# A change to a kernel

A Trainium2 kernel in raw Bass. Each change is traced through the code before it is run; then its result is given, and at the end why.

## The inputs

From the reference program:

~~~python
kernel_name = 'mk_decoder_postln_d1_seqx_r4_370b8a'
~~~

The reference program's inputs, by name, type and shape:

~~~text
x: float32 [2, 512, 1024]
ctx_4096: float32 [2, 1024, 1024]
L0_attn_w_q: float32 [1024, 4096]
L0_attn_w_k: float32 [1024, 1024]
L0_attn_w_v: float32 [1024, 1024]
L0_attn_w_o: float32 [4096, 1024]
L0_attn_w_lq: float32 [1024, 256]
L0_attn_w_lk: float32 [256, 4096]
L0_attn_w_lv: float32 [1024, 4096]
L0_attn_w_lo: float32 [4096, 1024]
L0_xattn_x1_scale: float32 [1]
L0_xattn_x1_zp: float32 [1]
L0_xattn_x2_scale: float32 [1]
L0_xattn_x2_zp: float32 [1]
L0_ffn_weight: float32 [1024, 1024]
~~~

## The kernel

This version passes the check below. Parts that the changes do not touch are left out, as marked.

~~~python
from contextlib import ExitStack
import numpy as np
import concourse.bass as bass
from concourse import mybir
ALU = mybir.AluOpType
ACT = mybir.ActivationFunctionType
F32 = mybir.dt.float32
F32R = mybir.dt.float32r
BF16 = mybir.dt.bfloat16
RMAX = bass.bass_isa.ReduceOp.max
P = 128
B, S, D = 2, 512, 1024
H, KVH, HD = 32, 8, 128
HG = H // KVH
LAT = 256
SC = 1024
FFN = 1024
KT = D // P
TT = S // P
N = 512
EPS = 1e-5
# ... lines 22 to 24 left out
QMIN, QMAX = 0.0, 255.0
ROUND = 1.5 * 2.0 ** 23
FP8_MAX, ABS_EPS = 448.0, 1e-12
# ... lines 28 to 31 left out
RAW, SPLIT = 4, 6
# ... lines 33 to 36 left out
UNITS = 8
# ... lines 38 to 40 left out
SPW = 1280
# ... lines 42 to 63 left out
def program(nc, wstream, xt, x, ctxt, wf, cos, sin, mask, ident, quant, out):
    ctx = ExitStack()
    with ctx:
# ... lines 67 to 123 stand in the diff
        v_raw = scratch[:, 2048:2560]
        x_raw = [scratch[:, 1024 * i:1024 * (i + 1)] for i in range(2)]
        BANK_A = [ctx.enter_context(nc.psum_tensor(f"bank_a{i}", [P, N], F32)) for i in range(4)]
        BANK_B = [ctx.enter_context(nc.psum_tensor(f"bank_b{i}", [P, N], F32)) for i in range(4)]
# ... lines 128 to 132 left out
        raw_in = [sem(f"raw_in{s}") for s in range(RAW)]
# ... lines 134 to 154 left out
        pT_ready = sem("pT_ready")
        pT_hi_done, pT_lo_done = sem("pT_hi_done"), sem("pT_lo_done")
# ... lines 157 to 178 stand in the diff
        w_max, x_max = sem("w_max"), sem("x_max")
        w_all, x_all = sem("w_all"), sem("x_all")
        wf_clipped, wf_hi_done, wf_lo_done = sem("wf_clipped"), sem("wf_hi_done"), sem("wf_lo_done")
# ... lines 182 to 184 left out
        y_done, y_out = sem("y_done"), sem("y_out")
        def wait(eng, s, value):
            if not isinstance(value, int) or value > 0:
                eng.wait_ge(s, value)
# ... lines 189 to 197 left out
        def _(sp):
            def load(b, g, c, pos, n):
                slot = RAW_SLOT[pos]
                if RAW_BACK[n]:
# ... lines 202 to 213 stand in the diff
            for table, src in ((cos_sb, cos), (sin_sb, sin), (mask_sb, mask), (ident_sb, ident)):
                sp.dma_start(table[:], src).then_inc(consts_in, 16)
            for b in range(B):
                if b == 0:
# ... lines 218 to 223 stand in the diff
                        sp.wait_ge(x1_out, 16 * TT * b)
                        load_acc(b)
# ... lines 226 to 254 stand in the diff
            def low(b, g, c, pos):
                pool.wait_ge(hi_done, chunk(b, g, c) + 1)
# ... lines 257 to 262 stand in the diff
                for c in range(CHUNKS):
                    low(b, 0, c, c)
                with pool.Fori(1, KVH) as g:
                    for c in range(CHUNKS):
# ... lines 267 to 280 stand in the diff
                r, s = RAW_SLOT[pos], SPLIT_SLOT[pos]
                steps = g - n[0]
                act.wait_ge(raw_in[r], 16 * (RAW_USE[n[1]] + steps * RAW_PER_GROUP[r]))
                if SPLIT_BACK[n[1]]:
                    act.wait_ge(chunk_used, chunk(b, g, c) - SPLIT_BACK[n[1]] + 1)
                nc.scalar.activation(w_hi[:, s], w_raw[:, r], ACT.Copy).then_inc(hi_done, 1)
# ... lines 287 to 311 left out
            def exponentials(G, u):
                for i, (_, _, at, w) in enumerate(TRI):
                    act.wait_ge(masked, 4 * (UNITS * G + u) + i + 1)
                    part = probs[:, u % 2, at:at + w]
                    nc.scalar.activation(part, part, ACT.Exp, bias=row_min[:, u % 2, i:i + 1], scale=-1.0,
                                         accum_out=row_sum[:, u % 2, i:i + 1]).then_inc(exped, 1)
            def pT_high(G, u):
                for i, (bank, at, w) in enumerate(PT_BANKS):
                    act.wait_ge(pT_ready, 3 * (UNITS * G + u) + i + 1)
                    nc.scalar.activation(pT_hi[:, at:at + w], BANK_B[bank][:, 0:w], ACT.Copy).then_inc(pT_hi_done, 1)
            def o_high(G, u):
                act.wait_ge(o_ready, UNITS * G + u + 1)
                nc.scalar.activation(o_hi[:, u], BANK_B[3][:], ACT.Copy).then_inc(o_hi_done, 1)
# ... lines 325 to 334 stand in the diff
                    high_ahead(b, g, c, tg)
                    if c == 1 and tg:
                        o_high(G - 1, UNITS - 1)
                    if 2 <= c < 6:
                        rotated_high(G, c - 2, lk_hi[:, c - 2])
                    if c == 6:
                        act.wait_ge(chunk_used, chunk(b, g, C_Q))
                        nc.scalar.activation(v_raw, BANK_B[1][:], ACT.Copy).then_inc(v_copied, 1)
                    if c == 7:
                        rotated_high(G, 4, k_hi[:])
                    if c == 9:
# ... lines 346 to 351 stand in the diff
                        rotated_high(G, c - 10, q_hi[:, c - 15])
                    if c == C_PREV:
                        for t in range(TT):
                            act.wait_ge(*bank_done(lv_ready, G, t, chunk(b, g, C_PREV)))
                            nc.scalar.activation(lv_hi[:, t], BANK_B[t][:], ACT.Copy).then_inc(lv_hi_done, 1)
# ... lines 357 to 367 left out
            for b in range(B):
# ... lines 369 to 374 left out
                for l in range(2):
                    act.wait_ge(*((chunk_used, chunk(b, 0, 0)) if l else (lq_ready, b + 1)))
                    nc.scalar.activation(lq_hi[:, l], BANK_A[l][:], ACT.Copy).then_inc(lq_hi_done, 1)
# ... lines 378 to 380 left out
                o_high(KVH * (b + 1) - 1, UNITS - 1)
                for c in range(C_TAIL):
                    high_ahead(b, KVH, c, KVH)
# ... lines 384 to 416 stand in the diff
                    nc.scalar.activation(x2T_hi[:, i, N * half:N * (half + 1)], BANK_B[2 * (i % 2) + half][:],
                                         ACT.Copy).then_inc(x2T_hi_done, 1)
            x2T_high(0)
            for i in range(NT):
# ... lines 421 to 424 left out
        def _(dve):
# ... lines 426 to 438 left out
            def mask_scores(G, u):
                for i, (_, bank, at, w) in enumerate(TRI):
                    col = at - N * bank
# ... lines 442 to 447 left out
            def normalise(G, u):
# ... lines 449 to 451 left out
                for i, (_, _, at, w) in enumerate(TRI):
                    part = probs[:, u % 2, at:at + w]
                    nc.vector.tensor_scalar(part, part, row_inv[:, u % 2, i:i + 1], None,
                                            ALU.mult).then_inc(normed, 1)
            def pT_low(G, u):
                for i, (bank, at, w) in enumerate(PT_BANKS):
                    dve.wait_ge(pT_hi_done, 3 * (UNITS * G + u) + i + 1)
                    nc.vector.tensor_tensor(pT_lo[:, at:at + w], BANK_B[bank][:, 0:w],
                                            pT_hi[:, at:at + w].bitcast(F32), ALU.subtract).then_inc(pT_lo_done, 1)
            def o_low(G, u):
                dve.wait_ge(o_hi_done, UNITS * G + u + 1)
                nc.vector.tensor_tensor(o_lo[:, u], BANK_B[3][:], o_hi[:, u].bitcast(F32),
                                        ALU.subtract).then_inc(o_lo_done, 1)
            def add_part(b, p, half, used, first):
                if first:
                    dve.wait_ge(acc_in, 16 * (b + 1))
                for t in range(TT):
                    dve.wait_ge(*bank_done(part_ready, p, t, used))
                    if not first:
# ... lines 471 to 476 stand in the diff
                    for half in range(2):
                        dve.wait_ge(added, 4 * (p + half) + t + 1)
                        nc.vector.bn_stats(stats[:, t, half], acc[:, t, N * half:N * (half + 1)]).then_inc(ln_stats, 1)
                    dve.wait_ge(ln_stats, 2 * (TT * b + t + 1))
                    nc.vector.bn_aggr(moments[:, t], stats[:, t].rearrange("p a n -> p (a n)")).then_inc(ln_moments, 1)
                for t in range(TT):
                    dve.wait_ge(ln_root, TT * b + t + 1)
                    nc.vector.reciprocal(spread[:, t:t + 1], spread[:, t:t + 1]).then_inc(ln_inv, 1)
                    dve.wait_ge(ln_inv, TT * b + t + 1)
                    nc.vector.tensor_scalar(acc[:, t], acc[:, t], moments[:, t, 0:1], spread[:, t:t + 1],
                                            ALU.subtract, ALU.mult).then_inc(ln_done, 1)
            def group(b, g, first):
# ... lines 489 to 493 left out
                for i in range(ROPES):
# ... lines 495 to 500 left out
                    if i == HG:
                        rotated_low(G, i, hi, lo)
                        dve.wait_ge(v_hi_done, G + 1)
# ... lines 504 to 512 stand in the diff
                                            ALU.subtract).then_inc(lv_lo_done, 1)
                mask_scores(G, 0)
                normalise(G, 0)
                mask_scores(G, 1)
                for u in range(UNITS):
# ... lines 518 to 523 left out
                        add_part(b, p + u // 2, u // 2 - 2, chunk(b, g, C_PREV + 4 + 2 * u), first)
                    if u + 1 < UNITS:
# ... lines 526 to 538 stand in the diff
                        x_low(0, quarter)
                for l in range(2):
                    dve.wait_ge(lq_hi_done, 2 * b + l + 1)
                    nc.vector.tensor_tensor(lq_lo[:, l], BANK_A[l][:], lq_hi[:, l].bitcast(F32),
# ... lines 543 to 548 stand in the diff
                o_low(KVH * (b + 1) - 1, UNITS - 1)
                p = 4 * KVH * (b + 1) - 2
                for half in range(2):
                    if b + 1 < B:
# ... lines 553 to 673 stand in the diff
                for half in range(2):
                    dve.wait_ge(x2T_hi_done, 2 * i + half + 1)
                    part = slice(N * half, N * (half + 1))
                    nc.vector.tensor_tensor(x2T_lo[:, i, part], BANK_B[2 * (i % 2) + half][:],
                                            x2T_hi[:, i, part].bitcast(F32), ALU.subtract).then_inc(x2T_lo_done, 1)
            dve.wait_ge(wf_lo_done, KT)
# ... lines 680 to 682 left out
            for i in range(NT):
                if i + 2 < NT:
                    clip_x2(i + 2)
                if i + 1 < NT:
# ... lines 687 to 693 stand in the diff
                moments_of(i, NT + i)
                layernorm(i, NT + i, y_done)
        @block.tensor
        def _(pe):
# ... lines 698 to 706 left out
            def scores(G, u):
# ... lines 708 to 714 left out
                for i, (qt, bank, at, w) in enumerate(TRI):
# ... lines 716 to 720 left out
                    col = at - N * bank
# ... lines 722 to 771 left out
            def group(b, g, first):
# ... lines 773 to 839 left out
                def own(i):
# ... lines 841 to 844 left out
                def part(i):
# ... lines 846 to 859 left out
            for b in range(B):
# ... lines 861 to 882 left out
                pe.wait_ge(o_lo_done, UNITS * KVH * (b + 1))
                for i in range(C_TAIL):
                    output(b, KVH, i, TAIL_POS + i, i, p, 4, lambda t: (added, 4 * (p - 1) + t + 1))
            def column_sums(b):
                for half in range(2):
# ... lines 888 to 894 stand in the diff
            def transpose_q1(i):
                pe.wait_ge(q1_done, i + 1)
                if i >= 2:
                    pe.wait_ge(q1T_done, i - 1)
                for k in range(KT):
                    last = nc.tensor.transpose(BANK_B[i % 2][:].bitcast(BF16)[:, P * k:P * (k + 1)],
                                               q1[:, i % 2, P * k:P * (k + 1)], ident_b[:])
                last.then_inc(q1T_ready, 1)
            def cross_product(i):
                pe.wait_ge(q1T_done, i + 1)
                for half in range(2):
                    if i >= 2:
                        pe.wait_ge(cross_read, 2 * (i - 2) + half + 1)
                    for k in range(KT):
                        last = nc.tensor.matmul(BANK_A[2 * (i % 2) + half][:], q1T[:, i % 2, P * k:P * (k + 1)],
                                                q2[:, KT * (i // TT) + k, N * half:N * (half + 1)],
                                                start=k == 0, stop=k == KT - 1)
                for k in range(KT):
                    last = nc.tensor.matmul(BANK_B[3][:, i:i + 1], q1T[:, i % 2, P * k:P * (k + 1)], ones[:, 0:1],
# ... lines 914 to 929 stand in the diff
                for half in range(2):
                    if i >= 2:
                        pe.wait_ge(x2T_lo_done, 2 * (i - 2) + half + 1)
# ... lines 933 to 939 stand in the diff
                if i + 1 < NT:
                    transpose_x2(i + 1)
                pe.wait_ge(x2T_lo_done, 2 * (i + 1))
                if i == 0:
                    pe.wait_ge(wf_lo_done, KT)
                for half in range(2):
                    if i >= 2:
                        pe.wait_ge(ffn_read, 2 * (i - 2) + half + 1)
                    part = slice(N * half, N * (half + 1))
# ... lines 949 to 954 left out
def kernel(x, ctx_4096, L0_attn_w_q, L0_attn_w_k, L0_attn_w_v, L0_attn_w_o, L0_attn_w_lq, L0_attn_w_lk,
# ... lines 956 to 979 left out
    freqs = np.outer(np.arange(S, dtype=np.float32), inv_freq).T
    cos = np.concatenate([np.cos(freqs)] * 2).astype(np.float32)
    sin = np.concatenate([np.sin(freqs), -np.sin(freqs)]).astype(np.float32)
    mask = np.zeros((P, S), np.float32)
# ... lines 984 to 992 stand in the diff
    args = {}
    for name, a in arrays.items():
        arrays[name] = np.ascontiguousarray(a)
        args[name] = nc.dram_tensor(name, a.shape, mybir.dt.from_np(a.dtype), kind="ExternalInput").ap()
# ... lines 997 to 1001 left out
~~~

## The check

Each version is built for the chip and then run in the instruction-level simulator with its race detector on. The run must end, and the outputs must be finite and agree with the reference within bounds. A version can fail by a data race, a semaphore race, a deadlock, NaN or inf, wrong values, a read of memory that it has not written, or a refusal by the build. The simulator fills memory that was never written with NaN and refuses most reads of bytes that still belong to an earlier tile.

## Change 1, to the kernel above

~~~diff
--- before.py
+++ after.py
@@ -67,57 +67,61 @@
         def sem(name):
             return ctx.enter_context(nc.semaphore(name))
         x1_dram = nc.dram_tensor("x1_scratch", (B, P, TT, D), F32, kind="Internal").ap()
+        q2_dram = nc.dram_tensor("q2_scratch", (2 * B * KT, P, N), BF16, kind="Internal").ap()
+        NT = B * TT
+        def sb(name, shape, dt, stack=ctx):
+            return stack.enter_context(nc.sbuf_tensor(name, shape, dt))
+        cos_sb, sin_sb, mask_sb = (sb(n, [P, S], F32) for n in ("cos_sb", "sin_sb", "mask_sb"))
+        ident_sb = sb("ident_sb", [P, P], F32)
+        ones, ident_b = sb("ones", [P, P], BF16), sb("ident_b", [P, P], BF16)
+        row_min, row_sum, row_inv = (sb(n, [P, 2, TT], F32) for n in ("row_min", "row_sum", "row_inv"))
+        stats = sb("stats", [P, NT, 2, 6], F32)
+        moments = sb("moments", [P, NT, 2], F32)
+        spread, shift = sb("spread", [P, NT], F32), sb("shift", [P, NT], F32)
+        row_abs = sb("row_abs", [P, NT], F32)
+        qv = sb("qv", [P, 4], F32)
+        sc = sb("sc", [P, 32], F32)
+        stage = sb("stage", [P, N], F32)
+        stage_q = sb("stage_q", [P, N], BF16)
         with ExitStack() as mem:
-            def sb(name, shape, dt):
-                return mem.enter_context(nc.sbuf_tensor(name, shape, dt))
-            xT_hi, xT_lo = (sb(n, [P, KT, S], F32R) for n in ("xT_hi", "xT_lo"))
-            acc = sb("acc", [P, TT, D], F32)
-            lq_hi, lq_lo = (sb(n, [P, 2, S], F32R) for n in ("lq_hi", "lq_lo"))
-            k_hi, k_lo = (sb(n, [P, S], F32R) for n in ("k_hi", "k_lo"))
-            v_hi, v_lo = (sb(n, [P, TT, HD], F32R) for n in ("v_hi", "v_lo"))
-            q_hi, q_lo = (sb(n, [P, HG, S], F32R) for n in ("q_hi", "q_lo"))
-            lk_hi, lk_lo = (sb(n, [P, HG, S], F32R) for n in ("lk_hi", "lk_lo"))
-            lv_hi, lv_lo = (sb(n, [P, TT, HG * HD], F32R) for n in ("lv_hi", "lv_lo"))
-            o_hi, o_lo = (sb(n, [P, UNITS, S], F32R) for n in ("o_hi", "o_lo"))
-            probs = sb("probs", [P, 2, SPW], F32)
-            pT_hi, pT_lo = (sb(n, [P, SPW], F32R) for n in ("pT_hi", "pT_lo"))
-            w_raw = sb("w_raw", [P, RAW, N], F32)
-            w_hi, w_lo = (sb(n, [P, SPLIT, N], F32R) for n in ("w_hi", "w_lo"))
-            cos_sb, sin_sb, mask_sb = (sb(n, [P, S], F32) for n in ("cos_sb", "sin_sb", "mask_sb"))
-            ident_sb = sb("ident_sb", [P, P], F32)
-            row_min, row_sum, row_inv = (sb(n, [P, 2, TT], F32) for n in ("row_min", "row_sum", "row_inv"))
-            stats = sb("stats", [P, TT, 2, 6], F32)
-            moments = sb("moments", [P, TT, 2], F32)
-            spread = sb("spread", [P, TT], F32)
-            eps_sb = sb("eps_sb", [P, 1], F32)
-        NT = B * TT
+            xT_hi, xT_lo = (sb(n, [P, KT, S], F32R, mem) for n in ("xT_hi", "xT_lo"))
+            lq_hi, lq_lo = (sb(n, [P, 2, S], F32R, mem) for n in ("lq_hi", "lq_lo"))
+            k_hi, k_lo = (sb(n, [P, S], F32R, mem) for n in ("k_hi", "k_lo"))
+            v_hi, v_lo = (sb(n, [P, TT, HD], F32R, mem) for n in ("v_hi", "v_lo"))
+            q_hi, q_lo = (sb(n, [P, HG, S], F32R, mem) for n in ("q_hi", "q_lo"))
+            lk_hi, lk_lo = (sb(n, [P, HG, S], F32R, mem) for n in ("lk_hi", "lk_lo"))
+            lv_hi, lv_lo = (sb(n, [P, TT, HG * HD], F32R, mem) for n in ("lv_hi", "lv_lo"))
+            probs = sb("probs", [P, 2, SPW], F32, mem)
+            pT_hi, pT_lo = (sb(n, [P, SPW], F32R, mem) for n in ("pT_hi", "pT_lo"))
+            acc = sb("acc", [P, TT, D], F32, mem)
+            o_hi, o_lo = (sb(n, [P, UNITS, S], F32R, mem) for n in ("o_hi", "o_lo"))
+            w_raw = sb("w_raw", [P, RAW, N], F32, mem)
+            w_hi, w_lo = (sb(n, [P, SPLIT, N], F32R, mem) for n in ("w_hi", "w_lo"))
+        AHEAD_OF_ACC = 2 * (KT * S + 2 * S + 2 * S + 3 * HG * S + SPW) + 2 * SPW
+        OF_ACC = TT * D
         with ExitStack() as mem:
-            def sb(name, shape, dt):
-                return mem.enter_context(nc.sbuf_tensor(name, shape, dt))
-            xs = sb("xs", [P, NT, D], F32)
-            wf_hi, wf_lo = (sb(n, [P, KT, FFN], F32R) for n in ("wf_hi", "wf_lo"))
-            qv = sb("qv", [P, 4], F32)
-            sc = sb("sc", [P, 32], F32)
-            ident_f = sb("ident_f", [P, P], F32)
-            stats2 = sb("stats2", [P, NT, 2, 6], F32)
-            moments2 = sb("moments2", [P, NT, 2], F32)
-            spread2 = sb("spread2", [P, NT], F32)
-            row_abs, w_abs = sb("row_abs", [P, NT], F32), sb("w_abs", [P, KT], F32)
-            with ExitStack() as own:
-                def sb1(name, shape, dt):
-                    return own.enter_context(nc.sbuf_tensor(name, shape, dt))
-                raw = sb1("raw", [P, KT, D], F32)
-                q2 = sb1("q2", [P, B * KT, D], BF16)
-                q1_f = sb1("q1_f", [P, 2, D], F32)
-                q1 = sb1("q1", [P, 2, D], BF16)
-                q1T = sb1("q1T", [P, 2, D], BF16)
-                cross = sb1("cross", [P, 2, D], F32)
-                corr = sb1("corr", [P, B, D], F32)
-                ones = sb1("ones", [P, P], BF16)
-                ident_b = sb1("ident_b", [P, P], BF16)
-            with ExitStack() as own:
-                x2T_hi, x2T_lo = (own.enter_context(nc.sbuf_tensor(n, [P, NT, D], F32R)) for n in ("x2T_hi", "x2T_lo"))
-                clipped = own.enter_context(nc.sbuf_tensor("clipped", [P, 2, D], F32))
+            xs = sb("xs", [P, TT, D], F32, mem)
+            wf_raw = sb("wf_raw", [P, KT, D], F32, mem)
+            q2 = sb("q2", [P, B * KT, D], BF16, mem)
+            q1_f = sb("q1_f", [P, D], F32, mem)
+            q1 = sb("q1", [P, 2, D], BF16, mem)
+            q1T = sb("q1T", [P, 2, D], BF16, mem)
+            cross = sb("cross", [P, 2, D], F32, mem)
+            x1_corr = sb("x1_corr", [P, 2, D], F32, mem)
+            corr = sb("corr", [P, B, D], F32, mem)
+        with ExitStack() as mem:
+            sb("ahead_of_wf", [P, AHEAD_OF_ACC + OF_ACC], F32, mem)
+            wf_hi, wf_lo = (sb(n, [P, KT, FFN], F32R, mem) for n in ("wf_hi", "wf_lo"))
+        with ExitStack() as mem:
+            sb("ahead_of_x2T", [P, TT * D], F32, mem)
+            x2T_hi, x2T_lo = (sb(n, [P, NT, D], F32R, mem) for n in ("x2T_hi", "x2T_lo"))
+            clipped = sb("clipped", [P, 2, D], F32, mem)
+        def tile(i):
+            return xs[:, i] if i < TT else acc[:, i - TT]
+        IS1, IS2, Z1, Z2, RZ1, RZ2, D1, D2, S12, KD, ND1, ND2, RS = range(13)
+        XS, WS, INV, C1, C2, C3, EPS_AT, W_PART, W_RUN, W_ALL, X_PART, X_ALL = range(13, 25)
+        def col(c):
+            return sc[:, c:c + 1]
         scratch = probs[:].rearrange("p a n -> p (a n)")
         rope_a = [scratch[:, 1024 * i:1024 * i + 512] for i in range(2)]
         rope_b = [scratch[:, 1024 * i + 512:1024 * i + 1024] for i in range(2)]
@@ -157,22 +161,31 @@
         o_ready, o_hi_done, o_lo_done = sem("o_ready"), sem("o_hi_done"), sem("o_lo_done")
         part_ready = sem("part_ready")
         added = sem("added")
-        eps_set = sem("eps_set")
         ln_stats, ln_moments = sem("ln_stats"), sem("ln_moments")
         ln_root, ln_inv, ln_done = sem("ln_root"), sem("ln_inv"), sem("ln_done")
         x1_out = sem("x1_out")
-        qv_in, ident_in = sem("qv_in"), sem("ident_in")
-        ctx_in = [sem(f"ctx_in{k}") for k in range(KT)]
-        xs_in = sem("xs_in")
+        qv_in = sem("qv_in")
+        stage_in = sem("stage_in")
+        affine = sem("affine")
+        piece_clipped = sem("piece_clipped")
+        q2_done = sem("q2_done")
+        q2_out = sem("q2_out")
+        piece_turn = sem("piece_turn")
+        w_part_done, w_run_done = sem("w_part_done"), sem("w_run_done")
+        q2_in = [sem(f"q2_in{n}") for n in range(B * KT)]
+        xs_in = [sem(f"xs_in{t}") for t in range(TT)]
+        wf_in = [sem(f"wf_in{k}") for k in range(KT)]
         scalars = sem("scalars")
         tables = sem("tables")
         dve_step = sem("dve_step")
-        affine = sem("affine")
-        q2_done = sem("q2_done")
+        q1_shifted = sem("q1_shifted")
         q1_done = sem("q1_done")
         q1T_ready, q1T_done = sem("q1T_ready"), sem("q1T_done")
         colsum_ready, corr_done = sem("colsum_ready"), sem("corr_done")
-        rowsum_ready = sem("rowsum_ready")
+        rowsum_ready, rowsum_read = sem("rowsum_ready"), sem("rowsum_read")
+        x1_corr_done = sem("x1_corr_done")
+        cross_summed = sem("cross_summed")
+        shifts_ready = sem("shifts_ready")
         cross_read = sem("cross_read")
         moments_ready, roots_ready = sem("moments_ready"), sem("roots_ready")
         x2_done = sem("x2_done")
@@ -202,12 +215,24 @@
                     sp.wait_ge(lo_done, chunk(b, g, c) - RAW_BACK[n] + 1)
                 row = chunk(0, g, c)
                 sp.dma_start(w_raw[:, slot], wstream[row]).then_inc(raw_in[slot], 16)
+            def pieces(G, c):
+                if c == 1:
+                    wait(sp, w_part_done, G)
+                    sp.sem_inc(piece_turn, 1)
+                    sp.dma_start(stage[:], ctxt[2 * G]).then_inc(stage_in, 16)
+                if c in (14, 26):
+                    j = (14, 26).index(c)
+                    sp.wait_ge(q2_done, 2 * G + j + 1)
+                    sp.sem_inc(piece_turn, 1)
+                    sp.dma_start(q2_dram[2 * G + j], stage_q[:]).then_inc(q2_out, 16)
+                    sp.dma_start(stage[:], wf[G] if j else ctxt[2 * G + 1]).then_inc(stage_in, 16)
             def load_acc(b):
                 sp.dma_start(acc[:].rearrange("p t n -> p (t n)"), x[b]).then_inc(acc_in, 16)
             def store_x1(b):
                 for t in range(TT):
                     sp.wait_ge(ln_done, TT * b + t + 1)
                     sp.dma_start(x1_dram[b, :, t], acc[:, t]).then_inc(x1_out, 16)
+            sp.dma_start(qv[:], quant).then_inc(qv_in, 16)
             for quarter in range(4):
                 load_x(sp, 0, quarter)
                 load(0, 0, quarter - C_LQ, LQ_POS + quarter, chunk(0, 0, quarter - C_LQ))
@@ -218,6 +243,7 @@
                     load_acc(0)
                 for c in range(CHUNKS):
                     load(b, 0, c, c, chunk(b, 0, c))
+                    pieces(KVH * b, c)
                     if b and c == 20:
                         store_x1(b - 1)
                     if b and c == 26:
@@ -226,29 +252,25 @@
                 with sp.Fori(1, KVH) as g:
                     for c in range(CHUNKS):
                         load(b, g, c, c, chunk(b, 1, c))
+                        pieces(g + KVH * b, c)
                 for c in range(C_TAIL):
                     load(b, KVH, c, TAIL_POS + c, chunk(b, KVH, c))
                 if b + 1 < B:
                     for c in range(C_LQ):
                         load(b + 1, 0, c - C_LQ, LQ_POS + c, chunk(b + 1, 0, c - C_LQ))
-            store_x1(B - 1)
-            sp.wait_ge(x1_out, 16 * TT * B)
-            sp.dma_start(qv[:], quant).then_inc(qv_in, 16)
-            sp.dma_start(ident_f[:], ident).then_inc(ident_in, 16)
+            sp.wait_ge(o_ready, UNITS * KVH * B)
+            sp.wait_ge(q2_out, 16 * 2 * KVH * B)
             for n in range(B * KT):
-                b, k = divmod(n, KT)
-                if b:
-                    sp.wait_ge(q2_done, n - KT + 1)
-                sp.dma_start(raw[:, k], ctxt[b, k]).then_inc(ctx_in[k], 16)
-                if n == 1:
-                    for i in range(B):
-                        sp.dma_start(xs[:, TT * i:TT * (i + 1)], x1_dram[i]).then_inc(xs_in, 16)
+                sp.dma_start(q2[:, n].rearrange("p (h n) -> p h n", h=2),
+                             q2_dram[2 * n:2 * n + 2].rearrange("h p n -> p h n")).then_inc(q2_in[n], 16)
+                if n < TT:
+                    sp.dma_start(xs[:, n], x1_dram[0, :, n]).then_inc(xs_in[n], 16)
             for k in range(KT):
-                sp.wait_ge(q2_done, KT + k + 1)
-                sp.dma_start(raw[:, k], wf[k]).then_inc(ctx_in[k], 16)
+                sp.dma_start(wf_raw[:, k].rearrange("p (h n) -> p h n", h=2),
+                             wf[2 * k:2 * k + 2].rearrange("h p n -> p h n")).then_inc(wf_in[k], 16)
             for i in range(NT):
                 sp.wait_ge(y_done, i + 1)
-                sp.dma_start(out[i // TT, i % TT], xs[:, i]).then_inc(y_out, 16)
+                sp.dma_start(out[i // TT, i % TT], tile(i)).then_inc(y_out, 16)
             sp.wait_ge(y_out, 16 * NT)
         @block.gpsimd
         def _(pool):
@@ -257,6 +279,10 @@
                 r, s = RAW_SLOT[pos], SPLIT_SLOT[pos]
                 nc.gpsimd.tensor_tensor(w_lo[:, s], w_raw[:, r], w_hi[:, s].bitcast(F32),
                                         ALU.subtract).then_inc(lo_done, 1)
+            def wf_low(k):
+                pool.wait_ge(wf_hi_done, k + 1)
+                nc.gpsimd.tensor_tensor(wf_lo[:, k], wf_raw[:, k], wf_hi[:, k].bitcast(F32),
+                                        ALU.subtract).then_inc(wf_lo_done, 1)
             for b in range(B):
                 for c in range(C_LQ):
                     low(b, 0, c - C_LQ, LQ_POS + c)
@@ -267,14 +293,22 @@
                         low(b, g, c, c)
                 for c in range(C_TAIL):
                     low(b, KVH, c, TAIL_POS + c)
-            pool.wait_ge(w_max, 1)
-            nc.gpsimd.partition_all_reduce(sc[:, 21:22], sc[:, 20:21], P, RMAX).then_inc(w_all, 1)
-            for k in range(KT):
-                pool.wait_ge(wf_hi_done, k + 1)
-                nc.gpsimd.tensor_tensor(wf_lo[:, k], raw[:, k], wf_hi[:, k].bitcast(F32),
-                                        ALU.subtract).then_inc(wf_lo_done, 1)
+            pool.wait_ge(w_run_done, KVH * B)
+            nc.gpsimd.partition_all_reduce(col(W_ALL), col(W_RUN), P, RMAX).then_inc(w_all, 1)
+            for i in range(NT):
+                if i < TT:
+                    pool.wait_ge(xs_in[i], 16)
+                else:
+                    pool.wait_ge(ln_done, NT - TT + i - TT + 1)
+                pool.wait_ge(corr_done, 2 * (i // TT) + 2)
+                if i >= 2:
+                    pool.wait_ge(cross_summed, i - 1)
+                nc.gpsimd.tensor_tensor(x1_corr[:, i % 2], tile(i), corr[:, i // TT], ALU.add).then_inc(x1_corr_done, 1)
+                if i >= 1:
+                    wf_low(i - 1)
+            wf_low(KT - 1)
             pool.wait_ge(x_max, 1)
-            nc.gpsimd.partition_all_reduce(sc[:, 23:24], sc[:, 22:23], P, RMAX).then_inc(x_all, 1)
+            nc.gpsimd.partition_all_reduce(col(X_ALL), col(X_PART), P, RMAX).then_inc(x_all, 1)
         @block.scalar
         def _(act):
             def high(b, g, c, pos, n):
@@ -325,10 +359,14 @@
             def roots_of_x1(b):
                 for t in range(TT):
                     act.wait_ge(ln_moments, TT * b + t + 1)
-                    if b == 0 and t == 0:
-                        act.wait_ge(eps_set, 1)
+                    act.wait_ge(scalars, 1)
                     nc.scalar.activation(spread[:, t:t + 1], moments[:, t, 1:2], ACT.Sqrt,
-                                         bias=eps_sb[:]).then_inc(ln_root, 1)
+                                         bias=col(EPS_AT)).then_inc(ln_root, 1)
+            def shift_piece(G, j):
+                act.wait_ge(stage_in, 16 * (3 * G + j + 1))
+                act.wait_ge(scalars, 1)
+                nc.scalar.activation(stage[:], stage[:], ACT.Identity, bias=qv[:, 3:4],
+                                     scale=col(IS2)).then_inc(affine, 1)
             def group(b, g, tg):
                 G = g + KVH * b
                 for c in range(CHUNKS):
@@ -346,6 +384,8 @@
                         act.wait_ge(vT_ready, G + 1)
                         nc.scalar.activation(v_hi[:].rearrange("p t n -> p (t n)"), BANK_B[2][:],
                                              ACT.Copy).then_inc(v_hi_done, 1)
+                    if c in (8, 19):
+                        shift_piece(G, (8, 19).index(c))
                     if c == 11 and b and not tg:
                         roots_of_x1(b - 1)
                     if 15 <= c < 19:
@@ -384,33 +424,53 @@
                     if b + 1 < B:
                         if c in (0, 2, 4, 6):
                             split_x(b + 1, c // 2)
-            roots_of_x1(B - 1)
-            def shift_context(n):
-                act.wait_ge(ctx_in[n % KT], 16 * (n // KT + 1))
-                if n == 0:
-                    act.wait_ge(scalars, 1)
-                nc.scalar.activation(raw[:, n % KT], raw[:, n % KT], ACT.Identity, bias=qv[:, 3:4],
-                                     scale=sc[:, 1:2]).then_inc(affine, 1)
+            def shift_x1(i):
+                if i < TT:
+                    act.wait_ge(xs_in[i], 16)
+                else:
+                    act.wait_ge(ln_done, NT - TT + i - TT + 1)
+                if i:
+                    act.wait_ge(q1_done, i)
+                nc.scalar.activation(q1_f[:], tile(i), ACT.Identity, bias=qv[:, 1:2],
+                                     scale=col(IS1)).then_inc(q1_shifted, 1)
             def copy_q1T(i):
                 act.wait_ge(q1T_ready, i + 1)
                 nc.scalar.activation(q1T[:, i % 2], BANK_B[i % 2][:].bitcast(BF16), ACT.Copy).then_inc(q1T_done, 1)
+            def scale_cross(i):
+                act.wait_ge(rowsum_ready, i + 1)
+                nc.scalar.activation(col(RS), BANK_B[3][:, i:i + 1], ACT.Copy, scale=col(C3)).then_inc(rowsum_read, 1)
+                act.wait_ge(rowsum_read, i + 1)
+                if i >= 2:
+                    act.wait_ge(cross_summed, i - 1)
+                for half in range(2):
+                    nc.scalar.activation(cross[:, i % 2, N * half:N * (half + 1)], BANK_A[2 * (i % 2) + half][:],
+                                         ACT.Identity, bias=col(RS), scale=col(S12)).then_inc(cross_read, 1)
             def root(i, n):
                 act.wait_ge(moments_ready, n + 1)
-                nc.scalar.activation(spread2[:, i:i + 1], moments2[:, i, 1:2], ACT.Sqrt,
-                                     bias=sc[:, 24:25]).then_inc(roots_ready, 1)
-            for n in range(KT):
-                shift_context(n)
+                nc.scalar.activation(spread[:, i:i + 1], moments[:, i, 1:2], ACT.Sqrt,
+                                     bias=col(EPS_AT)).then_inc(roots_ready, 1)
+            def apply_layernorm(i):
+                act.wait_ge(shifts_ready, i + 1)
+                nc.scalar.activation(tile(i), tile(i), ACT.Identity, bias=shift[:, i:i + 1],
+                                     scale=spread[:, i:i + 1]).then_inc(x2_done, 1)
+            def wf_high(k):
+                act.wait_ge(wf_clipped, k + 1)
+                nc.scalar.activation(wf_hi[:, k], wf_raw[:, k], ACT.Copy).then_inc(wf_hi_done, 1)
+            shift_x1(0)
+            shift_x1(1)
             copy_q1T(0)
+            roots_of_x1(B - 1)
             for i in range(NT):
-                if i < TT:
-                    shift_context(KT + 2 * i)
-                    shift_context(KT + 2 * i + 1)
                 if i + 1 < NT:
                     copy_q1T(i + 1)
+                scale_cross(i)
+                if i + 2 < NT:
+                    shift_x1(i + 2)
                 root(i, i)
-            for k in range(KT):
-                act.wait_ge(wf_clipped, k + 1)
-                nc.scalar.activation(wf_hi[:, k], raw[:, k], ACT.Copy).then_inc(wf_hi_done, 1)
+                if i:
+                    wf_high(i - 1)
+                apply_layernorm(i)
+            wf_high(KT - 1)
             def x2T_high(i):
                 for half in range(2):
                     act.wait_ge(x2T_ready, 2 * i + half + 1)
@@ -471,6 +531,21 @@
                         dve.wait_ge(added, 4 * (p - 2) + t + 1)
                     where = acc[:, t, N * half:N * (half + 1)]
                     nc.vector.tensor_tensor(where, BANK_A[t][:], where, ALU.add).then_inc(added, 1)
+            def quantise_piece(G, j):
+                n = 2 * G + j
+                dve.wait_ge(affine, n + 1)
+                nc.vector.tensor_scalar(stage[:], stage[:], QMIN, QMAX, ALU.max, ALU.min).then_inc(piece_clipped, 1)
+                dve.wait_ge(piece_clipped, n + 1)
+                wait(dve, q2_out, 16 * n)
+                nc.vector.tensor_scalar(stage_q[:], stage[:], ROUND, col(RZ2), ALU.add,
+                                        ALU.subtract).then_inc(q2_done, 1)
+            def largest_weight(G):
+                dve.wait_ge(stage_in, 16 * (3 * G + 3))
+                wait(dve, w_run_done, G)
+                nc.vector.tensor_reduce(col(W_PART), stage[:], mybir.AxisListType.X, ALU.max,
+                                        apply_absolute_value=True).then_inc(w_part_done, 1)
+                dve.wait_ge(w_part_done, G + 1)
+                nc.vector.tensor_tensor(col(W_RUN), col(W_RUN), col(W_PART), ALU.max).then_inc(w_run_done, 1)
             def layernorm_of_x1(b):
                 p = 4 * KVH * (b + 1) - 2
                 for t in range(TT):
@@ -504,9 +579,11 @@
                         nc.vector.tensor_tensor(v_lo[:].rearrange("p t n -> p (t n)"), BANK_B[2][:],
                                                 v_hi[:].bitcast(F32).rearrange("p t n -> p (t n)"),
                                                 ALU.subtract).then_inc(v_lo_done, 1)
+                        quantise_piece(G, 0)
                     if i == HG and first and b:
                         layernorm_of_x1(b - 1)
                 rotated_low(G, ROPES - 1, *tiles[-1][2:])
+                quantise_piece(G, 1)
                 for t in range(TT):
                     dve.wait_ge(lv_hi_done, TT * G + t + 1)
                     nc.vector.tensor_tensor(lv_lo[:, t], BANK_B[t][:], lv_hi[:, t].bitcast(F32),
@@ -526,13 +603,38 @@
                         o_low(G, u)
                     if u + 2 < UNITS:
                         mask_scores(G, u + 2)
+                    if u == 3:
+                        largest_weight(G)
             def x_low(b, quarter):
                 dve.wait_ge(x_hi_done, 4 * b + quarter + 1)
                 k = slice(2 * quarter, 2 * quarter + 2)
                 nc.vector.tensor_tensor(xT_lo[:, k].rearrange("p k n -> p (k n)"), x_raw[quarter % 2],
                                         xT_hi[:, k].bitcast(F32).rearrange("p k n -> p (k n)"),
                                         ALU.subtract).then_inc(x_lo_done, 1)
-            nc.vector.memset(eps_sb[:], EPS).then_inc(eps_set, 1)
+            steps = [0]
+            def link(ins):
+                steps[0] += 1
+                ins.then_inc(dve_step, 1)
+                dve.wait_ge(dve_step, steps[0])
+            s1, z1, s2, z2 = (qv[:, c:c + 1] for c in range(4))
+            dve.wait_ge(qv_in, 16)
+            link(nc.vector.memset(col(EPS_AT), EPS))
+            link(nc.vector.memset(col(W_RUN), 0.0))
+            link(nc.vector.reciprocal(col(IS1), s1))
+            link(nc.vector.reciprocal(col(IS2), s2))
+            for z, zc, rz, d, nd in ((z1, Z1, RZ1, D1, ND1), (z2, Z2, RZ2, D2, ND2)):
+                link(nc.vector.tensor_scalar(col(zc), z, QMIN, QMAX, ALU.max, ALU.min))
+                link(nc.vector.tensor_scalar(col(rz), col(zc), ROUND, None, ALU.add))
+                link(nc.vector.tensor_scalar(col(zc), col(rz), ROUND, None, ALU.subtract))
+                link(nc.vector.tensor_tensor(col(d), z, col(zc), ALU.subtract))
+                link(nc.vector.tensor_scalar(col(nd), col(d), -1.0, None, ALU.mult))
+            link(nc.vector.tensor_tensor(col(S12), s1, s2, ALU.mult))
+            link(nc.vector.tensor_tensor(col(KD), col(D1), col(D2), ALU.mult))
+            link(nc.vector.tensor_scalar(col(KD), col(KD), float(SC), None, ALU.mult))
+            link(nc.vector.tensor_tensor(col(C1), col(ND1), col(S12), ALU.mult))
+            link(nc.vector.tensor_tensor(col(C2), col(KD), col(S12), ALU.mult))
+            nc.vector.tensor_tensor(col(C3), col(ND2), col(S12), ALU.mult).then_inc(scalars, 1)
+            dve.wait_ge(scalars, 1)
             for b in range(B):
                 if b == 0:
                     for quarter in range(4):
@@ -543,6 +645,8 @@
                                             ALU.subtract).then_inc(lq_lo_done, 1)
                 if b == 0:
                     dve.wait_ge(consts_in, 64)
+                    link(nc.vector.memset(ones[:], 1.0))
+                    nc.vector.tensor_copy(ident_b[:], ident_sb[:]).then_inc(tables, 1)
                 group(b, 0, True)
                 with dve.Fori(1, KVH) as g:
                     group(b, g, False)
@@ -553,121 +657,76 @@
                         x_low(b + 1, 2 * half)
                         x_low(b + 1, 2 * half + 1)
                     add_part(b, p + half, half, chunk(b, KVH, 4 * half + 4), False)
-            layernorm_of_x1(B - 1)
-            steps = [0]
-            def link(ins):
-                steps[0] += 1
-                ins.then_inc(dve_step, 1)
-                dve.wait_ge(dve_step, steps[0])
-            def col(c):
-                return sc[:, c:c + 1]
-            s1, z1, s2, z2 = (qv[:, c:c + 1] for c in range(4))
-            IS1, IS2, Z1, Z2, RZ1, RZ2, D1, D2, S12, KD, ND1, ND2, RS = 0, 1, 2, 3, 4, 5, 6, 7, 8, 9, 10, 11, 12
-            XS, WS, INV = 13, 14, 15
-            dve.wait_ge(qv_in, 16)
-            dve.wait_ge(ident_in, 16)
-            link(nc.vector.memset(col(24), EPS))
-            link(nc.vector.memset(ones[:], 1.0))
-            nc.vector.tensor_copy(ident_b[:], ident_f[:]).then_inc(tables, 1)
-            link(nc.vector.reciprocal(col(IS1), s1))
-            link(nc.vector.reciprocal(col(IS2), s2))
-            for z, zc, rz, d, nd in ((z1, Z1, RZ1, D1, ND1), (z2, Z2, RZ2, D2, ND2)):
-                link(nc.vector.tensor_scalar(col(zc), z, QMIN, QMAX, ALU.max, ALU.min))
-                link(nc.vector.tensor_scalar(col(rz), col(zc), ROUND, None, ALU.add))
-                link(nc.vector.tensor_scalar(col(zc), col(rz), ROUND, None, ALU.subtract))
-                link(nc.vector.tensor_tensor(col(d), z, col(zc), ALU.subtract))
-                link(nc.vector.tensor_scalar(col(nd), col(d), -1.0, None, ALU.mult))
-            link(nc.vector.tensor_tensor(col(KD), col(D1), col(D2), ALU.mult))
-            link(nc.vector.tensor_scalar(col(KD), col(KD), float(SC), None, ALU.mult))
-            nc.vector.tensor_tensor(col(S12), s1, s2, ALU.mult).then_inc(scalars, 1)
-            dve.wait_ge(scalars, 1)
-            def quantise_context(n):
-                dve.wait_ge(affine, n + 1)
-                t = raw[:, n % KT]
-                link(nc.vector.tensor_scalar(t, t, QMIN, QMAX, ALU.max, ALU.min))
-                nc.vector.tensor_scalar(q2[:, n], t, ROUND, col(RZ2), ALU.add, ALU.subtract).then_inc(q2_done, 1)
             def quantise_x1(i):
-                if i == 0:
-                    dve.wait_ge(xs_in, 16 * B)
+                dve.wait_ge(q1_shifted, i + 1)
                 if i >= 2:
                     dve.wait_ge(q1T_ready, i - 1)
-                    dve.wait_ge(q1_done, i - 1)
-                t = q1_f[:, i % 2]
-                link(nc.vector.tensor_scalar(t, xs[:, i], col(IS1), z1, ALU.mult, ALU.add))
-                link(nc.vector.tensor_scalar(t, t, QMIN, QMAX, ALU.max, ALU.min))
-                nc.vector.tensor_scalar(q1[:, i % 2], t, ROUND, col(RZ1), ALU.add, ALU.subtract).then_inc(q1_done, 1)
+                link(nc.vector.tensor_scalar(q1_f[:], q1_f[:], QMIN, QMAX, ALU.max, ALU.min))
+                nc.vector.tensor_scalar(q1[:, i % 2], q1_f[:], ROUND, col(RZ1), ALU.add, ALU.subtract).then_inc(q1_done, 1)
             def correct(b):
                 for half in range(2):
                     dve.wait_ge(colsum_ready, 2 * b + half + 1)
-                    nc.vector.tensor_scalar(corr[:, b, N * half:N * (half + 1)], BANK_B[2][:], col(ND1), col(KD),
+                    nc.vector.tensor_scalar(corr[:, b, N * half:N * (half + 1)], BANK_B[2][:], col(C1), col(C2),
                                             ALU.mult, ALU.add).then_inc(corr_done, 1)
-                dve.wait_ge(corr_done, 2 * b + 2)
             def moments_of(i, n):
                 for half in range(2):
-                    link(nc.vector.bn_stats(stats2[:, i, half], xs[:, i, N * half:N * (half + 1)]))
-                nc.vector.bn_aggr(moments2[:, i], stats2[:, i].rearrange("p a n -> p (a n)")).then_inc(moments_ready, 1)
+                    link(nc.vector.bn_stats(stats[:, i, half], tile(i)[:, N * half:N * (half + 1)]))
+                nc.vector.bn_aggr(moments[:, i], stats[:, i].rearrange("p a n -> p (a n)")).then_inc(moments_ready, 1)
             def layernorm(i, n, done):
                 dve.wait_ge(roots_ready, n + 1)
-                link(nc.vector.reciprocal(spread2[:, i:i + 1], spread2[:, i:i + 1]))
-                nc.vector.tensor_scalar(xs[:, i], xs[:, i], moments2[:, i, 0:1], spread2[:, i:i + 1],
+                link(nc.vector.reciprocal(spread[:, i:i + 1], spread[:, i:i + 1]))
+                nc.vector.tensor_scalar(tile(i), tile(i), moments[:, i, 0:1], spread[:, i:i + 1],
                                         ALU.subtract, ALU.mult).then_inc(done, 1)
             def cross_residual(i):
-                dve.wait_ge(rowsum_ready, i + 1)
-                link(nc.vector.tensor_scalar(col(RS), BANK_B[3][:, i:i + 1], col(ND2), None, ALU.mult))
-                u = cross[:, i % 2]
-                for half in range(2):
-                    part = slice(N * half, N * (half + 1))
-                    nc.vector.scalar_tensor_tensor(out=u[:, part], in0=BANK_A[2 * (i % 2) + half][:], scalar=col(RS),
-                                                   in1=corr[:, i // TT, part], op0=ALU.add,
-                                                   op1=ALU.add).then_inc(cross_read, 1)
                 dve.wait_ge(cross_read, 2 * i + 2)
-                link(nc.vector.scalar_tensor_tensor(out=xs[:, i], in0=u, scalar=col(S12), in1=xs[:, i],
-                                                    op0=ALU.mult, op1=ALU.add))
+                dve.wait_ge(x1_corr_done, i + 1)
+                dve.wait_ge(q1_shifted, i + 1)
+                nc.vector.tensor_tensor(tile(i), cross[:, i % 2], x1_corr[:, i % 2], ALU.add).then_inc(cross_summed, 1)
+                dve.wait_ge(cross_summed, i + 1)
                 moments_of(i, i)
-            def finish_x2(i):
-                layernorm(i, i, x2_done)
+            def shift_of(i):
+                dve.wait_ge(roots_ready, i + 1)
+                link(nc.vector.reciprocal(spread[:, i:i + 1], spread[:, i:i + 1]))
+                nc.vector.tensor_scalar(shift[:, i:i + 1], moments[:, i, 0:1], spread[:, i:i + 1], -1.0,
+                                        ALU.mult, ALU.mult).then_inc(shifts_ready, 1)
+            def largest_x2(i):
                 dve.wait_ge(x2_done, i + 1)
-                link(nc.vector.tensor_reduce(row_abs[:, i:i + 1], xs[:, i], mybir.AxisListType.X, ALU.max,
+                link(nc.vector.tensor_reduce(row_abs[:, i:i + 1], tile(i), mybir.AxisListType.X, ALU.max,
                                              apply_absolute_value=True))
             def fp8_scale(c, biggest):
                 link(nc.vector.tensor_scalar(col(c), biggest, ABS_EPS, None, ALU.max))
                 link(nc.vector.reciprocal(col(c), col(c)))
                 link(nc.vector.tensor_scalar(col(c), col(c), FP8_MAX, None, ALU.mult))
+            def clip_weights(k):
+                dve.wait_ge(wf_in[k], 16)
+                link(nc.vector.tensor_scalar(wf_raw[:, k], wf_raw[:, k], col(WS), FP8_MAX, ALU.mult, ALU.min))
+                nc.vector.tensor_scalar(wf_raw[:, k], wf_raw[:, k], -FP8_MAX, None, ALU.max).then_inc(wf_clipped, 1)
             quantise_x1(0)
-            for n in range(KT):
-                quantise_context(n)
+            quantise_x1(1)
+            layernorm_of_x1(B - 1)
+            dve.wait_ge(w_all, 1)
+            fp8_scale(WS, col(W_ALL))
             correct(0)
-            quantise_x1(1)
             for i in range(NT):
+                if i == TT - 2:
+                    correct(1)
                 cross_residual(i)
                 if i + 2 < NT:
                     quantise_x1(i + 2)
-                if i < TT:
-                    quantise_context(KT + 2 * i)
-                    quantise_context(KT + 2 * i + 1)
-                if i == TT - 1:
-                    correct(1)
-                finish_x2(i)
-                if i >= TT:
-                    for k in (2 * (i - TT), 2 * (i - TT) + 1):
-                        dve.wait_ge(ctx_in[k], 16 * (B + 1))
-                        link(nc.vector.tensor_reduce(w_abs[:, k:k + 1], raw[:, k], mybir.AxisListType.X, ALU.max,
-                                                     apply_absolute_value=True))
-            nc.vector.tensor_reduce(col(20), w_abs[:], mybir.AxisListType.X, ALU.max).then_inc(w_max, 1)
-            nc.vector.tensor_reduce(col(22), row_abs[:], mybir.AxisListType.X, ALU.max).then_inc(x_max, 1)
-            dve.wait_ge(w_all, 1)
-            fp8_scale(WS, col(21))
-            for k in range(KT):
-                link(nc.vector.tensor_scalar(raw[:, k], raw[:, k], col(WS), FP8_MAX, ALU.mult, ALU.min))
-                nc.vector.tensor_scalar(raw[:, k], raw[:, k], -FP8_MAX, None, ALU.max).then_inc(wf_clipped, 1)
+                shift_of(i)
+                clip_weights(i)
+                if i:
+                    largest_x2(i - 1)
+            largest_x2(NT - 1)
+            nc.vector.tensor_reduce(col(X_PART), row_abs[:], mybir.AxisListType.X, ALU.max).then_inc(x_max, 1)
             dve.wait_ge(x_all, 1)
-            fp8_scale(XS, col(23))
+            fp8_scale(XS, col(X_ALL))
             link(nc.vector.tensor_tensor(col(INV), col(XS), col(WS), ALU.mult))
             link(nc.vector.reciprocal(col(INV), col(INV)))
             def clip_x2(i):
                 if i >= 2:
                     dve.wait_ge(x2T_ready, 2 * (i - 1))
-                link(nc.vector.tensor_scalar(clipped[:, i % 2], xs[:, i], col(XS), FP8_MAX, ALU.mult, ALU.min))
+                link(nc.vector.tensor_scalar(clipped[:, i % 2], tile(i), col(XS), FP8_MAX, ALU.mult, ALU.min))
                 nc.vector.tensor_scalar(clipped[:, i % 2], clipped[:, i % 2], -FP8_MAX, None,
                                         ALU.max).then_inc(x2_clipped, 1)
             def x2T_low(i):
@@ -687,7 +746,7 @@
                     x2T_low(i + 1)
                 for half in range(2):
                     dve.wait_ge(ffn_ready, 2 * i + half + 1)
-                    where = xs[:, i, N * half:N * (half + 1)]
+                    where = tile(i)[:, N * half:N * (half + 1)]
                     nc.vector.scalar_tensor_tensor(out=where, in0=BANK_A[2 * (i % 2) + half][:], scalar=col(INV),
                                                    in1=where, op0=ALU.mult, op1=ALU.add).then_inc(ffn_read, 1)
                 dve.wait_ge(ffn_read, 2 * i + 2)
@@ -888,7 +947,8 @@
                     if b or half:
                         pe.wait_ge(corr_done, 2 * b + half)
                     for k in range(KT):
-                        pe.wait_ge(q2_done, KT * b + k + 1)
+                        if not half:
+                            pe.wait_ge(q2_in[KT * b + k], 16)
                         last = nc.tensor.matmul(BANK_B[2][:], ones[:], q2[:, KT * b + k, N * half:N * (half + 1)],
                                                 start=k == 0, stop=k == KT - 1)
                     last.then_inc(colsum_ready, 1)
@@ -914,16 +974,16 @@
                                             start=k == 0, stop=k == KT - 1)
                 last.then_inc(rowsum_ready, 1)
             pe.wait_ge(tables, 1)
-            pe.wait_ge(scalars, 1)
+            pe.wait_ge(added, 4 * 4 * KVH * B)
+            transpose_q1(0)
             column_sums(0)
-            transpose_q1(0)
             for i in range(NT):
                 if i + 1 < NT:
                     transpose_q1(i + 1)
-                if i == TT:
+                if i == TT - 2:
                     column_sums(1)
                 if i:
-                    pe.wait_ge(cross_read, 2 * (i - 1) + 1)
+                    pe.wait_ge(rowsum_read, i)
                 cross_product(i)
             def transpose_x2(i):
                 pe.wait_ge(x2_clipped, i + 1)
@@ -933,7 +993,7 @@
                     for k in range(4):
                         last = nc.tensor.transpose(BANK_B[2 * (i % 2) + half][:, P * k:P * (k + 1)],
                                                    clipped[:, i % 2, P * (4 * half + k):P * (4 * half + k + 1)],
-                                                   ident_f[:])
+                                                   ident_sb[:])
                     last.then_inc(x2T_ready, 1)
             transpose_x2(0)
             for i in range(NT):
@@ -984,9 +1044,11 @@
     mask[:, S - P:] = np.where(np.tril(np.ones((P, P))) > 0, 0.0, MASKED)
     quant = np.concatenate([np.broadcast_to(np.asarray(a).reshape(1, 1), (P, 1)) for a in
                             (L0_xattn_x1_scale, L0_xattn_x1_zp, L0_xattn_x2_scale, L0_xattn_x2_zp)], axis=1)
+    def halves(w):
+        return np.asarray(w).reshape(-1, P, 2, N).transpose(0, 2, 1, 3).reshape(-1, P, N)
     arrays = {
         "wstream": np.stack(chunks), "xt": xt, "x": xr,
-        "ctx": np.asarray(ctx_4096).reshape(B, SC // P, P, D), "wf": np.asarray(L0_ffn_weight).reshape(KT, P, FFN),
+        "ctx": halves(ctx_4096), "wf": halves(L0_ffn_weight),
         "cos": cos, "sin": sin, "mask": mask, "ident": np.eye(P, dtype=np.float32), "quant": quant,
     }
     nc = bacc.Bacc("TRN2", target_bir_lowering=False, num_devices=1)
~~~

### Trace

1. Hunks in order.
   - Memory: shared tables, `stats`, `spread`, `sc`, `stage` and `stage_q` become permanent. `acc` moves behind `pT`. The tail buffers, `wf_hi`/`wf_lo` and `x2T`/`clipped` are three further overlays.
   - Semaphores: `piece_turn`, `q2_out`, `w_run_done`, `q2_in[16]`, `xs_in[4]`, `wf_in[8]` and others are added.
   - SP: `pieces` streams context and weight halves through `stage`. The tail reloads `q2`, `xs` and `wf_raw`.
   - Pool: reduces W_RUN, builds `x1_corr`, and interleaves `wf_low`.
   - ACT: `shift_piece`, `shift_x1`, `scale_cross`, `apply_layernorm`, `wf_high`.
   - DVE: scalars first, then `quantise_piece`, `largest_weight` and a new tail.
   - PE: new waits, `column_sums(1)` at i=2, `ident_sb`. Host: `halves`.

2. Do the overlays line up? Sizes are in fp32 words per partition. Attention: xT 8192, lq 2048, k 1024, v 1024, q 4096, lk 4096, lv 4096, probs 2560, pT 2560 = 29696. `AHEAD_OF_ACC` = 2*(4096+1024+1024+6144+1280)+2560 = 29696. Then acc runs to 33792, o to 41984, w_raw to 44032, w_hi/w_lo to 50176. Tail: xs 4096, wf_raw to 12288, q2 to 20480, q1_f 21504, q1 22528, q1T 23552, cross 25600, x1_corr 27648, corr 29696. That stops exactly at acc. wf_hi/lo take 33792..50176. x2T takes 4096..20480, clipped to 22528. No tail buffer touches acc.

3. Space in bytes. 50176*4 = 200704. Permanent: 6144+512+512+96+384+64+64+32+16+128+2048+1024 = 11024. The sum is 211728 against about 212,800, leaving about 1,100 for alignment. It fits, if lines left out allocate nothing large.

4. Piece stream, G=0. SP c=1 loads `stage`, `stage_in`=16. ACT c=8 waits 16*(0+1), `affine`=1. DVE clips, waits `piece_clipped` 1, writes `stage_q`, `q2_done`=1. SP c=14 waits 1, sends `stage_q` out and refills `stage` (32). ACT c=19 waits 32; DVE waits `q2_out` 16 before rewriting `stage_q`. SP c=26 waits `q2_done` 2 and loads wf[0] (48). `largest_weight` waits 48. At G=1, SP c=1 waits `w_part_done` 1 before overwriting `stage`. G=15 ends at `stage_in` 768, `q2_out` 512, which equals 16*2*8*2.

5. Can two DMAs share a count ambiguously? The Trainium skill's DMA page warns that two in-flight DMAs on one semaphore fill each other's count. Each `stage` load is issued only after the previous piece was consumed. The nth output follows a `q2_done` whose DVE instruction waited `q2_out` 16n. One is in flight per semaphore. `xs_in`, `q2_in` and `wf_in` are one semaphore per transfer.

6. Deadlock in the stream? SP at c=14 has already issued chunks 0..14. The needed DVE step follows v_lo, produced from ACT c=9. At c=26, the need is ACT c=19 and the last rope, high part at c=18. `high_ahead` distance is left out. SP c=1 of the next group needs u==3 of the previous one, whose part uses chunk C_PREV+10 at most, already loaded. The printed lines show no cycle.

7. W_RUN: `memset` to 0 is linked before use. W_PART rewrite waits `w_run_done` G, and the max waits `w_part_done` G+1. Pool waits 16. All ordered.

8. Are old bytes dead when the tail DMAs land? `sp.wait_ge(o_ready, UNITS * KVH * B)` is the last attention product; PE matmuls complete in order, so xT, lq, k, v, q and lk reads precede it. The writers of those buffers were themselves awaited by PE. ACT's `q1_f` over lv comes behind `xs_in[0]`, issued after that wait. `wf_hi` over o and weights waits `wf_clipped`, and DVE has by then passed the final `part_ready`. x1_dram[0] is read after SP waited `x1_out` 64 at b=1.

9. Is batch 1's x1 ready? Tiles 4..7 are acc. The wait is NT-TT+i-TT+1: i=4 gives 5, i=7 gives 8, matching `ln_done` with b=1. acc is never stored for b=1 and never reloaded.

10. Tail startup. ACT shift_x1(0); DVE quantise 0; shift_x1(1) waits `q1_done` 1; DVE quantise 1. PE waits `added` 4*4*8*2=256, the count after part 63. PE transposes, ACT copies, then roots serve DVE's layernorm. Pool has reduced W_RUN, so `w_all` arrives. correct(0) follows column_sums(0). No circular wait.

11. Trip i=0: ACT copy_q1T(1), scale_cross(0), shift_x1(2) after `q1_done` 2, root, layernorm. DVE cross_residual(0), quantise_x1(2), shift_of, clip_weights(0). Trip i=2: DVE correct(1) and PE column_sums(1) both precede tile 2's work; PE's half 1 waits `corr_done` 3, given by correct(1). transpose_q1(3) needs `q1_done` 4, made in trip 1. Trip 7: no new shift; wf_high(6), then wf_high(7) after the loop with `wf_clipped` 8.

12. Could copy_q1T(i+1) overwrite q1T still read by cross_product(i-1)? Its `q1T_ready` comes from a transpose issued after that product, and the tensor-engine page states MATMULs complete in program order. `q1_f` is held by `q1_done` i; `cross` and `x1_corr` by `cross_summed` i-1; in-place tile(i) by `q1_shifted` and `x1_corr_done`.

13. PSUM: BANK_B[3] gets column i while ACT reads column i-1? PE waits `rowsum_read` i first. `start` clears bits over the bank, but the PSUM page says data stays, and each column is finished and read. BANK_A reuse waits `cross_read` 2(i-2)+half+1. RS rewriting follows `moments_ready` of the previous tile, later than its `cross_read` count.

14. Values: RS = rowsum*ND2*S12; cross = A*S12+RS; corr = colsum*ND1*S12+KD*S12. This is the former sum times S12. Shift = -mean*inv, applied as x*inv+shift. `halves` gives 32 context and 16 weight pieces, and the paired reload restores each row. The `q1` affine now rounds once, so a rare level may flip by one, small against a bound.

15. x2T_hi covers wf_raw exactly. Pool's wf_low(7) precedes its `x_all` reduction, which DVE waits before any `x2_clipped`, then PE, then ACT writes. Clipped covers q1_f and q1, long consumed. Operands: GpSimd touches no PSUM; the new two-input DVE ops start at partition 0. `piece_turn` is raised only by SP's own `sem_inc`, is never cleared and has no waiter, and so cannot race.

16. Weighing: no fault was found. The riskiest new access is the tail DMA into `q2`/`wf_raw` over attention buffers, closed by the `o_ready` wait. Remaining doubt lies in the tight space and omitted lines. The forecast is a pass.

Verdict before the run: it passes the check (chance of passing: 80 in 100).

### Result

The version passed the check.

## Why change 1 passed

A near version deadlocked:

~~~text
DeadlockException: Deadlock detected!
simulate(): machine quiescent with 23 timeline(s) still parked — deadlock:
  core 0 I-10584: parked on SemWait { wait: SyncWait { sync_type: semaphore, id: 194, ant_name: Some("corr_done"), wait_mode: sem_ge_imm, wait_value: Some(3), wait_reg: None }, receive_overhead_ns: 29 }
  core 0 I-1086: parked on SemWait { wait: SyncWait { sync_type: semaphore, id: 217, ant_name: Some("y_done"), wait_mode: sem_ge_imm, wait_value: Some(1), wait_reg: None }, receive_overhead_ns: 0 }
[cut]
~~~

From that version to this one:

~~~diff
--- before.py
+++ after.py
@@ -171,4 +171,5 @@
         q2_done = sem("q2_done")
         q2_out = sem("q2_out")
+        piece_turn = sem("piece_turn")
         w_part_done, w_run_done = sem("w_part_done"), sem("w_run_done")
         q2_in = [sem(f"q2_in{n}") for n in range(B * KT)]
@@ -218,8 +219,10 @@
                 if c == 1:
                     wait(sp, w_part_done, G)
+                    sp.sem_inc(piece_turn, 1)
                     sp.dma_start(stage[:], ctxt[2 * G]).then_inc(stage_in, 16)
                 if c in (14, 26):
                     j = (14, 26).index(c)
                     sp.wait_ge(q2_done, 2 * G + j + 1)
+                    sp.sem_inc(piece_turn, 1)
                     sp.dma_start(q2_dram[2 * G + j], stage_q[:]).then_inc(q2_out, 16)
                     sp.dma_start(stage[:], wf[G] if j else ctxt[2 * G + 1]).then_inc(stage_in, 16)
@@ -706,4 +709,6 @@
             correct(0)
             for i in range(NT):
+                if i == TT - 2:
+                    correct(1)
                 cross_residual(i)
                 if i + 2 < NT:
@@ -713,6 +718,4 @@
                 if i:
                     largest_x2(i - 1)
-                if i == TT - 2:
-                    correct(1)
             largest_x2(NT - 1)
             nc.vector.tensor_reduce(col(X_PART), row_abs[:], mybir.AxisListType.X, ALU.max).then_inc(x_max, 1)
~~~

The fragile place is tile 2. On PE, `if i == TT - 2: column_sums(1)` stands before `cross_product(2)`. Its half 0 waits for `corr_done` 2, which `correct(0)` gave. Its half 1 reuses `BANK_B[2]` and waits for `corr_done` 3. Only the first instruction of `correct(1)` gives that count. In this version DVE runs `correct(1)` before `cross_residual(2)`, so half 1 goes on.

The near version ran `correct(1)` at the end of trip 2. DVE then entered `cross_residual(2)` first, whose `dve.wait_ge(cross_read, 2 * i + 2)` asks for 6. ACT raises `cross_read` from 4 to 6 only after `rowsum_ready` 3, which ends `cross_product(2)` on PE. PE was still in `column_sums(1)`. The cycle is PE on `corr_done` 3, DVE on `cross_read` 6, ACT on `rowsum_ready` 3.

The message prints the first member, `corr_done` with `wait_value: Some(3)`. The SP wait for `y_done` 1 only follows from it. The DVE and ACT waits are cut from the message, so those two come from the code. The deciding rule also comes from the code: each queue runs its waits in program order, so the consumer that frees the bank must come before the wait that depends on PE getting past it.

On a chip. No chip run of this version is shown, and a pass in the simulator leaves that open.

The trace in hindsight. The forecast was right. Step 11 decided it: it places `correct(1)` and `column_sums(1)` before tile 2's work and matches `corr_done` 3. It does not say that `cross_residual(2)` would block if placed first, and step 16 names another access as the riskiest.

One detail of step 8 is false: `wf_hi` takes words 33792..41984, which is `o_hi` and `o_lo` alone, and it is `wf_lo` that lies over the weight buffers. The conclusion holds, because Pool writes `wf_lo` only after `wf_hi_done`, which follows `wf_clipped`. Recounted: 211728 bytes with about 1,100 spare, `stage_in` 768, `q2_out` 512, `added` 256 and `ln_done` 5 to 8 all hold.

Step 6 rests on left-out lines for the distance of `high_ahead`, and step 3 on there being no unseen allocation. The pass settles both for build and simulator, and also the value tolerance assumed in step 14.

To carry over. When two queues share one PSUM bank through a count and the shared work is moved into a pipelined loop, compare its place on both queues against the neighbouring waits: the consumer must come before any wait that needs work the producer issues behind its own wait for that consumer.
